# A change to a kernel

A Trainium2 kernel in raw Bass for eight cores. Each change is traced through the code before it is run; then its result is given, and at the end why.

## The inputs

From the reference program:

~~~python
kernel_name = 'mk_rec_standalone_d1_rec_r8_d2cd60'
_drawn_inputs = setup_inputs
def setup_inputs(seed: int=0):
    np.random.seed(seed)
    _w = jnp.asarray
    def _rec_inputs():
        import jax
        import jax.numpy as jnp
        _rk = jax.random.key(seed)
        r_inputs = -7.10856e-05 + 0.999911 * jax.random.normal(jax.random.fold_in(_rk, 1), (2048, 128, 128), jnp.float32)
        return r_inputs
    r_inputs = _rec_inputs()
    def _L0_rec_setup():
        import jax, jax.numpy as jnp
        import numpy as np
        BS, F, E = (512, 128, 128)
        A, NH = (128, 2)
        key = jax.random.key(seed)
        ks = jax.random.split(key, 12)
        s = 0.02
        return {'inputs': jax.random.normal(ks[0], (BS, F, E), dtype=jnp.float32), 'unary_w': jax.random.normal(ks[1], (NH, E), dtype=jnp.float32) * s, 'unary_b': jax.random.normal(ks[2], (NH,), dtype=jnp.float32) * s, 'wq_w': jax.random.normal(ks[3], (A, E), dtype=jnp.float32) * s, 'wq_b': jax.random.normal(ks[4], (A,), dtype=jnp.float32) * s, 'wk_w': jax.random.normal(ks[5], (A, E), dtype=jnp.float32) * s, 'wk_b': jax.random.normal(ks[6], (A,), dtype=jnp.float32) * s, 'wv_w': jax.random.normal(ks[7], (A, E), dtype=jnp.float32) * s, 'wv_b': jax.random.normal(ks[8], (A,), dtype=jnp.float32) * s, 'res_w': jax.random.normal(ks[9], (E, E), dtype=jnp.float32) * s, 'res_b': jax.random.normal(ks[10], (E,), dtype=jnp.float32) * s}
    _L0_rec_all = _L0_rec_setup()
    _L0_rec_in = {k: v for k, v in _L0_rec_all.items() if k in ('unary_w', 'unary_b', 'wq_w', 'wq_b', 'wk_w', 'wk_b', 'wv_w', 'wv_b', 'res_w', 'res_b')}
    del _L0_rec_all
    return {'r_inputs': r_inputs, 'L0_rec_unary_w': _L0_rec_in['unary_w'], 'L0_rec_unary_b': _L0_rec_in['unary_b'], 'L0_rec_wq_w': _L0_rec_in['wq_w'], 'L0_rec_wq_b': _L0_rec_in['wq_b'], 'L0_rec_wk_w': _L0_rec_in['wk_w'], 'L0_rec_wk_b': _L0_rec_in['wk_b'], 'L0_rec_wv_w': _L0_rec_in['wv_w'], 'L0_rec_wv_b': _L0_rec_in['wv_b'], 'L0_rec_res_w': _L0_rec_in['res_w'], 'L0_rec_res_b': _L0_rec_in['res_b']}
def setup_inputs(seed=0):
    import zlib
    import numpy as np
    out = dict(_drawn_inputs(seed))
    spreads = {}
    factors = {'L0_rec_unary_b': 200.0,
     'L0_rec_wq_w': 8.0,
     'L0_rec_wq_b': 8.0,
     'L0_rec_wk_w': 8.0,
     'L0_rec_wk_b': 8.0}
    for name, (base, spread) in spreads.items():
        noise = np.random.default_rng([zlib.crc32(name.encode()), seed]).standard_normal(out[name].shape)
        drawn = base * np.exp(spread * noise) if base else spread * noise
        out[name] = jnp.asarray(drawn.astype(out[name].dtype))
    for name, factor in factors.items():
        out[name] = (out[name] * factor).astype(out[name].dtype)
    return out
~~~

## The kernel

This version passes the check below.

~~~python
from contextlib import ExitStack
import concourse.bass as bass
from concourse import mybir
F32 = mybir.dt.float32
F32R = mybir.dt.float32r
ALU = mybir.AluOpType
ACT = mybir.ActivationFunctionType
AX = mybir.AxisListType
CORES = 8
GROUP = 4
SPAN = 8
QUERY, KEY = 0, 1
def attention_kernel(nc, x, w_qk, w_vru, b_qk, b_vru, out):
    GROUPS, E, _, F = x.shape
    A = w_qk.shape[2]
    VRU = w_vru.shape[1]
    VR = 2 * A
    NH = VRU - VR
    DPH = A // NH
    FH = F // NH
    N = NH * FH
    SPAN_BS = SPAN * GROUP
    INV_SQRT = float(DPH) ** -0.5
    assert NH == 2 and F == E == A == N == 128 and GROUPS % SPAN == 0
    assert INV_SQRT == 0.125
    def exists(t):
        return 0 <= t < GROUPS
    def wait(eng, sem, value):
        if value > 0:
            eng.wait_ge(sem, value)
    with ExitStack() as ctx:
        def sb(name, shape, dtype=F32):
            return ctx.enter_context(nc.sbuf_tensor(name, shape, dtype))
        BANK = 512
        def bank(name, banks=1):
            return ctx.enter_context(nc.psum_tensor(name, [128, banks * BANK], F32))
        def sem(name):
            return ctx.enter_context(nc.semaphore(name))
        X_RING, SPLIT_RING, VR_RING, QK_RING, V_RING, ATTN_RING, ROW_RING, OUT_RING = 6, SPAN + 3, SPAN + 6, 4, 4, 4, 4, 3
        ident = sb("ident", [128, 128])
        wqk = sb("wqk", [E, 2, A])
        wqk_hi = sb("wqk_hi", [E, 2, A], F32R)
        wqk_lo = sb("wqk_lo", [E, 2, A], F32R)
        wvru = sb("wvru", [E, VRU])
        wvru_hi = sb("wvru_hi", [E, VRU], F32R)
        wvru_lo = sb("wvru_lo", [E, VRU], F32R)
        w_mean = sb("w_mean", [E, 2, NH, DPH])
        bqk = sb("bqk", [A, NH, 2])
        b_centred = sb("b_centred", [A, 2])
        ones = sb("ones", [1, F])
        b_row = sb("b_row", [1, VRU])
        bvru = sb("bvru", [F, VRU])
        x_in = sb("x_in", [E, X_RING, GROUP, F])
        x_hi = sb("x_hi", [E, SPLIT_RING, GROUP, F], F32R)
        x_lo = sb("x_lo", [E, SPLIT_RING, GROUP, F], F32R)
        xsum = sb("xsum", [E, 2, NH, SPAN_BS])
        offset = sb("offset", [A, 2, 2, NH, SPAN_BS])
        vr = sb("vr", [F, VR_RING, 2 * NH, GROUP, DPH])
        v = sb("v", [N, V_RING, NH, GROUP, DPH])
        qk = sb("qk", [128, QK_RING, 2, GROUP, NH + 1, FH])
        neg_max = sb("neg_max", [N, 2, NH, GROUP])
        row_sum = sb("row_sum", [N, ROW_RING, NH, GROUP])
        row_inv = sb("row_inv", [N, ROW_RING, NH, GROUP])
        attn = sb("attn", [N, ATTN_RING, NH, GROUP, N])
        attn_t = sb("attn_t", [N, 2, GROUP, NH, N])
        o_sb = sb("o_sb", [F, OUT_RING, GROUP, A])
        u_logit = sb("u_logit", [F, 2, SPAN_BS, NH])
        u_neg_max = sb("u_neg_max", [SPAN_BS, NH])
        u_exp = sb("u_exp", [SPAN_BS, NH, F])
        u_sum = sb("u_sum", [SPAN_BS, NH])
        u_inv = sb("u_inv", [SPAN_BS, NH])
        u_soft = sb("u_soft", [SPAN_BS, NH, NH, FH])
        unary = sb("unary", [N, 2, NH, SPAN_BS])
        vru_banks = bank("vru_banks", 2)
        qk_bank = bank("qk_bank")
        s_banks = bank("s_banks", NH)
        t_banks = bank("t_banks", 2)
        o_bank = bank("o_bank")
        x_loaded = [sem(f"x_loaded{r}") for r in range(X_RING)]
        qk_crossed = [sem(f"qk_crossed{r}") for r in range(QK_RING)]
        v_crossed = [sem(f"v_crossed{r}") for r in range(V_RING // 2)]
        out_stored = [sem(f"out_stored{r}") for r in range(OUT_RING)]
        wvru_loaded, b_row_loaded = sem("wvru_loaded"), sem("b_row_loaded")
        wqk_loaded, bqk_loaded = sem("wqk_loaded"), sem("bqk_loaded")
        ones_ready, b_spread, bvru_ready = sem("ones_ready"), sem("b_spread"), sem("bvru_ready")
        wq_scaled, wqk_hi_ready = sem("wq_scaled"), sem("wqk_hi_ready")
        ident_zeroed, ident_ready = sem("ident_zeroed"), sem("ident_ready")
        constant_step = sem("constant_step")
        wvru_hi_ready, wvru_lo_ready, constants_ready = sem("wvru_hi_ready"), sem("wvru_lo_ready"), sem("constants_ready")
        hi_ready, lo_ready = sem("hi_ready"), sem("lo_ready")
        xsum_ready, xsum_share_ready = sem("xsum_ready"), sem("xsum_share_ready")
        mean_ready, offset_ready = sem("mean_ready"), sem("offset_ready")
        vru_ready, vru_copied = sem("vru_ready"), sem("vru_copied")
        qk_ready, qk_copied = sem("qk_ready"), sem("qk_copied")
        s_ready = sem("s_ready")
        max_ready, exp_done = sem("max_ready"), sem("exp_done")
        inv_ready = sem("inv_ready")
        attn_ready, attn_share_ready = sem("attn_ready"), sem("attn_share_ready")
        attn_t_ready, attn_t_copied = sem("attn_t_ready"), sem("attn_t_copied")
        attn_t_share_copied = sem("attn_t_share_copied")
        o_ready, o_copied = sem("o_ready"), sem("o_copied")
        u_turned, u_max_ready = sem("u_turned"), sem("u_max_ready")
        u_exp_done = sem("u_exp_done")
        u_inv_ready, u_soft_ready = sem("u_inv_ready"), sem("u_soft_ready")
        unary_turned, unary_copied = sem("unary_turned"), sem("unary_copied")
        first_bank = t_banks[:, 0:BANK]
        logits_turned = first_bank[0:SPAN_BS, 0:NH * F].rearrange("p (h n) -> p h n", h=NH)
        means = first_bank[:, 0:2 * NH * SPAN_BS].rearrange("p (w n) -> p w n", w=2)
        weights_turned = first_bank[:, 0:NH * SPAN_BS].rearrange("p (g b) -> p g b", g=NH)
        DMA = 16
        CONSTANTS = 5
        WARM, WARM_ON = 11, 2
        SHARED = 2
        FIRST = -SPAN - 1
        def span(t):
            return t // SPAN + 1
        def lanes(t):
            return slice(t % SPAN * GROUP, (t % SPAN + 1) * GROUP)
        def half(i):
            return slice(i * 64, (i + 1) * 64)
        def value_banks(u, pair):
            return s_banks if u < SPAN and pair == 1 else vru_banks
        def score_banks(c):
            return vru_banks if late(c) and c % 2 == 1 else s_banks
        def shared(c):
            return c >= GROUPS - SHARED
        def on_scalar(u):
            return u in (3, 5, 7, 9, 10, 11)
        def scalar_sums(u):
            return sum(on_scalar(w) for w in range(u + 1))
        def copied_by_vector(d, pair):
            return d in (GROUPS - 4, GROUPS - 3) or (d, pair) == (GROUPS - 1, 1)
        def wait_copied(eng, d, pair):
            if exists(d):
                so_far = [copied_by_vector(i // 2, i % 2) for i in range(2 * d + pair + 1)]
                if copied_by_vector(d, pair):
                    eng.wait_ge(attn_t_share_copied, sum(so_far))
                else:
                    eng.wait_ge(attn_t_copied, len(so_far) - sum(so_far))
        def late(c):
            return c + 2 >= GROUPS - SPAN
        block = ctx.enter_context(nc.Block())
        @block.sync
        def _(sp):
            def load(t):
                sp.dma_start(x_in[:, t % X_RING, :, :], x[t]).then_inc(x_loaded[t % X_RING], DMA)
            def token_values(t):
                sp.wait_ge(vru_copied, 2 * t + 4)
                wait(sp, o_ready, t - V_RING + 2)
                to, of = t % V_RING, t % VR_RING
                for g in range(NH):
                    for h in range(NH):
                        sp.dma_start(v[half(h), to:to + 2, g, :, :],
                                     vr[half(g), of:of + 2, h, :, :]).then_inc(v_crossed[to // 2], DMA)
            sp.dma_start(wvru[:, :], w_vru).then_inc(wvru_loaded, DMA)
            load(0)
            sp.dma_start(b_row[:, :], b_vru.unsqueeze(0)).then_inc(b_row_loaded, DMA)
            load(1)
            sp.dma_start(wqk[:, :, :], w_qk).then_inc(wqk_loaded, DMA)
            load(2)
            sp.dma_start(bqk[:, :, :], b_qk).then_inc(bqk_loaded, DMA)
            for t in range(3, X_RING):
                load(t)
            for s in range(FIRST, GROUPS + 5):
                e, ahead = s - 5, s + SPAN + X_RING
                if exists(s - 3) and s % 2 == 1:
                    token_values(s - 3)
                if exists(e):
                    sp.wait_ge(o_copied, e + 1)
                    sp.dma_start(out[e], o_sb[:, e % OUT_RING, :, :]).then_inc(out_stored[e % OUT_RING], DMA)
                if exists(s):
                    sp.wait_ge(qk_copied, 2 * s + 2)
                    sp.dma_start(qk[half(0), s % QK_RING, :, :, 1, :],
                                 qk[half(1), s % QK_RING, :, :, 0, :]).then_inc(qk_crossed[s % QK_RING], DMA)
                    sp.dma_start(qk[half(1), s % QK_RING, :, :, 1, :],
                                 qk[half(0), s % QK_RING, :, :, 2, :]).then_inc(qk_crossed[s % QK_RING], DMA)
                if ahead >= X_RING and exists(ahead):
                    sp.wait_ge(lo_ready, ahead - X_RING + 1)
                    wait(sp, xsum_ready, ahead - X_RING + 1 - scalar_sums(ahead - X_RING))
                    wait(sp, xsum_share_ready, scalar_sums(ahead - X_RING))
                    load(ahead)
            for r in range(OUT_RING):
                sp.wait_ge(out_stored[r], DMA * ((GROUPS - 1 - r) // OUT_RING + 1))
        @block.gpsimd
        def _(pool):
            nc.gpsimd.memset(ones[:, :], 1.0).then_inc(ones_ready, 1)
            nc.gpsimd.memset(ident[:, :], 0.0).then_inc(ident_zeroed, 1)
            pool.wait_ge(ident_zeroed, 1)
            nc.gpsimd.affine_select(out=ident[:, :], in_=ident[:, :], compare_op=ALU.not_equal, fill=1.0,
                                    base=0, pattern=[[-1, 128]], channel_multiplier=1).then_inc(ident_ready, 1)
            def low_part(a):
                pool.wait_ge(hi_ready, a + 1)
                nc.gpsimd.tensor_tensor(x_lo[:, a % SPLIT_RING, :, :], x_in[:, a % X_RING, :, :],
                                        x_hi[:, a % SPLIT_RING, :, :].bitcast(F32), ALU.subtract).then_inc(lo_ready, 1)
            def weights(c):
                if c % SPAN == 0:
                    pool.wait_ge(unary_copied, span(c))
                for g in range(NH - shared(c)):
                    pool.wait_ge(inv_ready, 2 * c + g + 1)
                    for b in range(GROUP):
                        at = c % SPAN * GROUP + b
                        last = nc.gpsimd.tensor_scalar(
                            attn[:, c % ATTN_RING, g, b, :], attn[:, c % ATTN_RING, g, b, :],
                            row_inv[:, c % ROW_RING, g, b:b + 1], unary[:, c // SPAN % 2, g, at:at + 1], ALU.mult, ALU.add)
                    last.then_inc(attn_ready, 1)
            def constants():
                pool.wait_ge(wqk_hi_ready, 1)
                for r in range(NH):
                    nc.gpsimd.tensor_tensor(w_mean[:, :, r, :], wqk[:, :, 0:DPH], wqk[:, :, DPH:A], ALU.add).then_inc(constants_ready, 1)
                nc.gpsimd.tensor_tensor(wqk_lo[:, :, :], wqk[:, :, :], wqk_hi[:, :, :].bitcast(F32), ALU.subtract).then_inc(constants_ready, 1)
                pool.wait_ge(bqk_loaded, DMA)
                nc.gpsimd.tensor_tensor(b_centred[:, :], bqk[:, 0, :], bqk[:, 1, :], ALU.subtract).then_inc(constant_step, 1)
                pool.wait_ge(constant_step, 1)
                nc.gpsimd.tensor_scalar(b_centred[:, QUERY:KEY], b_centred[:, QUERY:KEY], INV_SQRT / NH, None,
                                        ALU.mult).then_inc(constants_ready, 1)
                nc.gpsimd.tensor_scalar(b_centred[:, KEY:], b_centred[:, KEY:], 1.0 / NH, None, ALU.mult).then_inc(constants_ready, 1)
            for s in range(FIRST, GROUPS + 3):
                if exists(s + SPAN + 1):
                    low_part(s + SPAN + 1)
                if s == FIRST + 3:
                    constants()
                if exists(s - 3):
                    weights(s - 3)
        @block.scalar
        def _(act):
            def high_part(a):
                wait(act, qk_ready, 2 * (a - SPLIT_RING) + 2)
                act.wait_ge(x_loaded[a % X_RING], DMA * (a // X_RING + 1))
                nc.scalar.copy(x_hi[:, a % SPLIT_RING, :, :], x_in[:, a % X_RING, :, :]).then_inc(hi_ready, 1)
            def sums(u):
                for b in range(GROUP):
                    for g in range(NH):
                        at = u % SPAN * GROUP + b
                        if u < SPAN:
                            unused = attn[:, u // 2, g, b, 0:FH]
                        else:
                            unused = attn_t[:, (u - SPAN) // 2 % 2, b, g, half(u % 2)]
                        last = nc.scalar.activation(unused,
                                                    x_in[:, u % X_RING, b, g * FH:(g + 1) * FH], ACT.Copy,
                                                    accum_out=xsum[:, u // SPAN % 2, g, at:at + 1])
                last.then_inc(xsum_share_ready, 1)
            def attn_t_copy(d, pair):
                act.wait_ge(attn_t_ready, 2 * d + pair + 1)
                nc.scalar.copy(attn_t[:, d % 2, 2 * pair:2 * pair + 2, :, :].rearrange("p b g n -> p (b g n)"),
                               t_banks[:, pair * BANK:(pair + 1) * BANK]).then_inc(attn_t_copied, 1)
            def exponentials(c, g):
                act.wait_ge(max_ready, 2 * c + g + 1)
                for b in range(GROUP):
                    last = nc.scalar.activation(
                        attn[:, c % ATTN_RING, g, b, :], score_banks(c)[:, g * BANK + b * N:g * BANK + (b + 1) * N], ACT.Exp,
                        bias=neg_max[:, c % 2, g, b:b + 1], scale=1.0, accum_out=row_sum[:, c % ROW_RING, g, b:b + 1])
                last.then_inc(exp_done, 1)
            for s in range(FIRST, GROUPS):
                a, c, t = s + SPAN + 1, s - 3, s - 4
                if exists(a):
                    high_part(a)
                    if on_scalar(a):
                        sums(a)
                if s == FIRST + 2:
                    act.wait_ge(wqk_loaded, DMA)
                    nc.scalar.mul(wqk[:, QUERY, :], wqk[:, QUERY, :], INV_SQRT).then_inc(wq_scaled, 1)
                    act.wait_ge(wq_scaled, 1)
                    nc.scalar.copy(wqk_hi[:, :, :], wqk[:, :, :]).then_inc(wqk_hi_ready, 1)
                if s % SPAN == 1 and exists(s):
                    act.wait_ge(u_max_ready, span(s))
                    for h in range(NH):
                        nc.scalar.activation(u_exp[:, h, :], logits_turned[:, h, :], ACT.Exp,
                                             bias=u_neg_max[:, h:h + 1], scale=1.0,
                                             accum_out=u_sum[:, h:h + 1]).then_inc(u_exp_done, 1)
                if exists(c):
                    exponentials(c, 0)
                    exponentials(c, 1)
                if exists(t):
                    attn_t_copy(t, 0)
                    attn_t_copy(t, 1)
            for c in (GROUPS - 3, GROUPS - 2, GROUPS - 1):
                exponentials(c, 0)
                exponentials(c, 1)
            attn_t_copy(GROUPS - 2, 0)
            attn_t_copy(GROUPS - 2, 1)
            attn_t_copy(GROUPS - 1, 0)
        @block.vector
        def _(dve):
            dve.wait_ge(wvru_loaded, DMA)
            nc.vector.tensor_copy(wvru_hi[:, :], wvru[:, :]).then_inc(wvru_hi_ready, 1)
            dve.wait_ge(wvru_hi_ready, 1)
            nc.vector.tensor_tensor(wvru_lo[:, :], wvru[:, :], wvru_hi[:, :].bitcast(F32), ALU.subtract).then_inc(wvru_lo_ready, 1)
            dve.wait_ge(b_spread, 1)
            nc.vector.tensor_copy(bvru[:, :], qk_bank[:, 0:VRU]).then_inc(bvru_ready, 1)
            dve.wait_ge(bvru_ready, 1)
            def centre(s, which):
                dve.wait_ge(qk_ready, 2 * s + which + 1)
                nc.vector.tensor_tensor(
                    qk[:, s % QK_RING, which, :, 0:NH + 1:2, :].rearrange("p b g f -> p g b f"),
                    qk_bank[:, :].rearrange("p (b g f) -> p g b f", b=GROUP, g=NH),
                    offset[:, s // SPAN % 2, which, :, lanes(s)].unsqueeze(3).broadcast_to([A, NH, GROUP, FH]),
                    ALU.add).then_inc(qk_copied, 1)
            def sums(u):
                dve.wait_ge(x_loaded[u % X_RING], DMA * (u // X_RING + 1))
                nc.vector.tensor_reduce(xsum[:, u // SPAN % 2, :, lanes(u)].rearrange("p g b -> p b g"),
                                        x_in[:, u % X_RING, :, :].rearrange("p b (g f) -> p b g f", g=NH),
                                        AX.X, ALU.add).then_inc(xsum_ready, 1)
            def values(u, pair):
                dve.wait_ge(vru_ready, 2 * u + pair + 1)
                by_bank = value_banks(u, pair)[:, :].rearrange("p (k n) -> p k n", k=2)
                batches = slice(2 * pair, 2 * pair + 2)
                nc.vector.tensor_tensor(
                    vr[:, u % VR_RING, :, batches, :].rearrange("p c b d -> p b c d"),
                    by_bank[:, :, 0:VR].rearrange("p k (c d) -> p k c d", d=DPH),
                    bvru[:, 0:VR].rearrange("p (c d) -> p c d", d=DPH).unsqueeze(1).broadcast_to([F, 2, 2 * NH, DPH]),
                    ALU.add)
                at = u % SPAN * GROUP + 2 * pair
                nc.vector.tensor_tensor(
                    u_logit[:, u // SPAN % 2, at:at + 2, :], by_bank[:, :, VR:VRU],
                    bvru[:, VR:VRU].unsqueeze(1).broadcast_to([F, 2, NH]), ALU.add).then_inc(vru_copied, 1)
            def maxima(c):
                dve.wait_ge(s_ready, c + 1)
                for g in range(NH):
                    nc.vector.tensor_reduce(neg_max[:, c % 2, g, :],
                                            score_banks(c)[:, g * BANK:(g + 1) * BANK].rearrange("p (b n) -> p b n", b=GROUP),
                                            AX.X, ALU.max, negate=True).then_inc(max_ready, 1)
            def inverse(c, g):
                dve.wait_ge(exp_done, 2 * c + g + 1)
                nc.vector.reciprocal(row_inv[:, c % ROW_RING, g, :], row_sum[:, c % ROW_RING, g, :]).then_inc(inv_ready, 1)
            def weights(c, g):
                dve.wait_ge(inv_ready, 2 * c + g + 1)
                for b in range(GROUP):
                    at = c % SPAN * GROUP + b
                    last = nc.vector.tensor_scalar(
                        attn[:, c % ATTN_RING, g, b, :], attn[:, c % ATTN_RING, g, b, :],
                        row_inv[:, c % ROW_RING, g, b:b + 1], unary[:, c // SPAN % 2, g, at:at + 1], ALU.mult, ALU.add)
                last.then_inc(attn_share_ready, 1)
            def output(d):
                dve.wait_ge(o_ready, d + 1)
                wait(dve, out_stored[d % OUT_RING], DMA * (d // OUT_RING))
                nc.vector.tensor_tensor(
                    o_sb[:, d % OUT_RING, :, :].rearrange("p b (h d) -> p b h d", h=NH),
                    o_bank[:, :].rearrange("p (b h d) -> p b h d", b=GROUP, h=NH),
                    vr[:, d % VR_RING, NH:2 * NH, :, :].rearrange("p h b d -> p b h d"),
                    ALU.add).then_inc(o_copied, 1)
            def attn_t_copy(d, pair):
                dve.wait_ge(attn_t_ready, 2 * d + pair + 1)
                nc.vector.tensor_copy(attn_t[:, d % 2, 2 * pair:2 * pair + 2, :, :].rearrange("p b g n -> p (b g n)"),
                                      t_banks[:, pair * BANK:(pair + 1) * BANK]).then_inc(attn_t_share_copied, 1)
            for s in range(FIRST, GROUPS):
                u, c, d = s + SPAN, s - 3, s - 5
                j = s % SPAN
                if j == 1 and exists(s):
                    dve.wait_ge(u_turned, span(s))
                    nc.vector.tensor_reduce(u_neg_max[:, :], logits_turned,
                                            AX.X, ALU.max, negate=True).then_inc(u_max_ready, 1)
                if j == 3 and exists(s):
                    dve.wait_ge(unary_turned, span(s))
                    nc.vector.tensor_copy(unary[:, s // SPAN % 2, :, :], weights_turned).then_inc(unary_copied, 1)
                if exists(c):
                    maxima(c)
                if j == 0 and exists(s):
                    dve.wait_ge(mean_ready, span(s))
                    wait(dve, qk_copied, 2 * (s - SPAN))
                    nc.vector.scalar_tensor_tensor(
                        offset[:, s // SPAN % 2, :, :, :].rearrange("p w g b -> p w (g b)"),
                        means,
                        -1.0 / N,
                        b_centred[:, :].unsqueeze(2).broadcast_to([A, 2, NH * SPAN_BS]),
                        ALU.mult, ALU.add).then_inc(offset_ready, 1)
                if exists(d):
                    output(d)
                if exists(s):
                    wait(dve, offset_ready, span(s))
                    centre(s, QUERY)
                if exists(c):
                    inverse(c, 0)
                if exists(u):
                    values(u, 0)
                if s == 0:
                    sums(u)
                if exists(s) and exists(u + 1) and not on_scalar(u + 1):
                    sums(u + 1)
                if exists(c):
                    inverse(c, 1)
                if exists(s):
                    centre(s, KEY)
                if exists(u):
                    values(u, 1)
                if j == 1 and exists(s):
                    dve.wait_ge(u_exp_done, 2 * span(s))
                    nc.vector.reciprocal(u_inv[:, :], u_sum[:, :]).then_inc(u_inv_ready, 1)
                    dve.wait_ge(u_inv_ready, span(s))
                    nc.vector.tensor_tensor(
                        u_soft[:, :, :, :].rearrange("p g h f -> p h g f"),
                        u_exp[:, :, :].rearrange("p h (g f) -> p h g f", g=NH),
                        u_inv[:, :].unsqueeze(2).unsqueeze(3).broadcast_to([SPAN_BS, NH, NH, FH]), ALU.mult,
                    ).then_inc(u_soft_ready, 1)
                if s < -1 and not on_scalar(u + 1):
                    sums(u + 1)
            a, b, c, d = range(GROUPS - 4, GROUPS)
            maxima(b)
            output(a - 1)
            attn_t_copy(a, 0)
            inverse(b, 0)
            attn_t_copy(a, 1)
            maxima(c)
            inverse(b, 1)
            maxima(d)
            output(a)
            inverse(c, 0)
            attn_t_copy(b, 0)
            attn_t_copy(b, 1)
            inverse(c, 1)
            weights(c, 1)
            inverse(d, 0)
            output(b)
            inverse(d, 1)
            weights(d, 1)
            output(c)
            attn_t_copy(d, 1)
            output(d)
        @block.tensor
        def _(pe):
            pe.wait_ge(ident_ready, 1)
            for _ in range(WARM):
                nc.tensor.matmul(t_banks[:, 0:N], ident[:, :], ident[:, :], start=True, stop=True)
            pe.wait_ge(ones_ready, 1)
            pe.wait_ge(b_row_loaded, DMA)
            nc.tensor.matmul(qk_bank[:, 0:VRU], ones[:, :], b_row[:, :], start=True, stop=True).then_inc(b_spread, 1)
            for _ in range(WARM_ON):
                nc.tensor.matmul(t_banks[:, 0:N], ident[:, :], ident[:, :], start=True, stop=True)
            pe.wait_ge(wvru_lo_ready, 1)
            def project(s, which):
                wait(pe, qk_copied, 2 * s + which)
                if s == 0 and which == QUERY:
                    pe.wait_ge(bvru_ready, 1)
                hi, lo = (part[:, s % SPLIT_RING, :, :].rearrange("p b f -> p (b f)") for part in (x_hi, x_lo))
                nc.tensor.matmul(qk_bank[:, :], wqk_lo[:, which, :], hi, start=True, stop=False)
                nc.tensor.matmul(qk_bank[:, :], wqk_hi[:, which, :], lo, start=False, stop=False)
                nc.tensor.matmul(qk_bank[:, :], wqk_hi[:, which, :], hi, start=False, stop=True).then_inc(qk_ready, 1)
            def values(u, pair):
                wait(pe, lo_ready, u + 1)
                wait(pe, vru_copied, 2 * u + pair - (u < SPAN))
                for k in range(2):
                    to = value_banks(u, pair)[:, k * BANK:k * BANK + VRU]
                    hi, lo = (part[:, u % SPLIT_RING, 2 * pair + k, :] for part in (x_hi, x_lo))
                    nc.tensor.matmul(to, lo, wvru_hi[:, :], start=True, stop=False)
                    nc.tensor.matmul(to, hi, wvru_lo[:, :], start=False, stop=False)
                    last = nc.tensor.matmul(to, hi, wvru_hi[:, :], start=False, stop=True)
                last.then_inc(vru_ready, 1)
            def scores(c):
                pe.wait_ge(qk_crossed[c % QK_RING], 2 * DMA * (c // QK_RING + 1))
                if late(c):
                    pe.wait_ge(vru_copied, 2 * GROUPS)
                wait(pe, exp_done, 2 * (c - late(c - 1)))
                for b in range(GROUP):
                    for g in range(NH):
                        q, k = (qk[half(g), c % QK_RING, which, b, g:g + 2, :].rearrange("p h f -> p (h f)") for which in (QUERY, KEY))
                        last = nc.tensor.matmul(score_banks(c)[:, g * BANK + b * N:g * BANK + (b + 1) * N], q, k,
                                                start=True, stop=True)
                last.then_inc(s_ready, 1)
            def turn_attn(d, pair):
                shares = max(0, d - (GROUPS - SHARED) + 1)
                pe.wait_ge(attn_ready, 2 * d + 2 - shares)
                wait(pe, attn_share_ready, shares)
                wait_copied(pe, d - 1, pair)
                if pair == 0:
                    first_bank_read(d + 4)
                for b in range(2):
                    for g in range(NH):
                        at = pair * BANK + (b * NH + g) * N
                        last = nc.tensor.transpose(t_banks[:, at:at + N], attn[:, d % ATTN_RING, g, 2 * pair + b, :],
                                                   ident[:, :])
                last.then_inc(attn_t_ready, 1)
            def first_bank_read(s):
                if exists(s) and s % SPAN == 0:
                    pe.wait_ge(offset_ready, span(s))
                if exists(s) and s % SPAN == 1:
                    pe.wait_ge(u_exp_done, 2 * span(s))
                if exists(s) and s % SPAN == 3:
                    pe.wait_ge(unary_copied, span(s))
            def weighted(d):
                pe.wait_ge(v_crossed[d % V_RING // 2], NH * NH * DMA * (d // V_RING + 1))
                wait(pe, o_copied, d)
                for b in range(GROUP):
                    if b % 2 == 0:
                        wait_copied(pe, d, b // 2)
                    for h in range(NH):
                        for g in range(NH):
                            last = nc.tensor.matmul(
                                o_bank[half(g), b * A + h * DPH:b * A + (h + 1) * DPH],
                                attn_t[:, d % 2, b, g, h * FH:(h + 1) * FH], v[:, d % V_RING, g, b, :],
                                start=True, stop=True)
                last.then_inc(o_ready, 1)
            for s in range(FIRST, GROUPS):
                u, c, t, d = s + SPAN, s - 3, s - 4, s - 5
                j = s % SPAN
                if exists(c):
                    scores(c)
                if exists(d):
                    weighted(d)
                if exists(s):
                    project(s, QUERY)
                if exists(u):
                    values(u, 0)
                if exists(t):
                    turn_attn(t, 0)
                    turn_attn(t, 1)
                if exists(s):
                    project(s, KEY)
                if exists(u):
                    values(u, 1)
                if s == -1:
                    pe.wait_ge(constants_ready, CONSTANTS)
                if j == SPAN - 1 and exists(u):
                    pe.wait_ge(xsum_ready, u + 1 - scalar_sums(u))
                    wait(pe, xsum_share_ready, scalar_sums(u))
                    wait_copied(pe, t, 0)
                    for which in (QUERY, KEY):
                        last = nc.tensor.matmul(
                            means[:, which, :],
                            w_mean[:, which, :, :].rearrange("p r d -> p (r d)"),
                            xsum[:, u // SPAN % 2, :, :].rearrange("p g b -> p (g b)"), start=True, stop=True)
                    last.then_inc(mean_ready, 1)
                if j == 0 and exists(s):
                    pe.wait_ge(vru_copied, 2 * (s + SPAN))
                    pe.wait_ge(offset_ready, span(s))
                    wait_copied(pe, t, 0)
                    for h in range(NH):
                        last = nc.tensor.transpose(logits_turned[:, h, :],
                                                   u_logit[:, s // SPAN % 2, :, h], ident[:, :])
                    last.then_inc(u_turned, 1)
                if j == 2 and exists(s):
                    pe.wait_ge(u_soft_ready, span(s))
                    pe.wait_ge(u_exp_done, 2 * span(s))
                    wait_copied(pe, t, 0)
                    for g in range(NH):
                        last = nc.tensor.transpose(weights_turned[:, g, :],
                                                   u_soft[:, g, :, :].rearrange("p h f -> p (h f)"),
                                                   ident[0:SPAN_BS, 0:SPAN_BS])
                    last.then_inc(unary_turned, 1)
            a, b, c, d = range(GROUPS - 4, GROUPS)
            scores(b)
            weighted(a - 1)
            turn_attn(a, 0)
            turn_attn(a, 1)
            scores(c)
            scores(d)
            weighted(a)
            turn_attn(b, 0)
            turn_attn(b, 1)
            weighted(b)
            turn_attn(c, 0)
            turn_attn(c, 1)
            weighted(c)
            turn_attn(d, 0)
            turn_attn(d, 1)
            weighted(d)
def kernel(r_inputs, L0_rec_unary_w, L0_rec_unary_b, L0_rec_wq_w, L0_rec_wq_b, L0_rec_wk_w, L0_rec_wk_b,
           L0_rec_wv_w, L0_rec_wv_b, L0_rec_res_w, L0_rec_res_b):
    import numpy as np
    import concourse.bacc as bacc
    from concourse.bass_utils import run_bass_kernel_spmd
    BS, F, E = r_inputs.shape
    A = L0_rec_wq_w.shape[0]
    groups = BS // CORES // GROUP
    x = np.asarray(r_inputs).reshape(CORES, groups, GROUP, F, E).transpose(0, 1, 4, 2, 3)
    b_own = np.stack([np.asarray(L0_rec_wq_b), np.asarray(L0_rec_wk_b)], axis=1)
    shared = {
        "w_qk": np.stack([np.asarray(L0_rec_wq_w).T, np.asarray(L0_rec_wk_w).T], axis=1),
        "w_vru": np.concatenate([np.asarray(w).T for w in (L0_rec_wv_w, L0_rec_res_w, L0_rec_unary_w)], axis=1),
        "b_qk": np.stack([b_own, np.concatenate([b_own[A // 2:], b_own[:A // 2]], axis=0)], axis=1),
        "b_vru": np.concatenate([np.asarray(b) for b in (L0_rec_wv_b, L0_rec_res_b, L0_rec_unary_b)], axis=0),
    }
    shared = {name: np.ascontiguousarray(a) for name, a in shared.items()}
    in_maps = [{"x": np.ascontiguousarray(x[core])} | shared for core in range(CORES)]
    nc = bacc.Bacc("TRN2", target_bir_lowering=False, num_devices=1)
    args = [nc.dram_tensor(name, a.shape, F32, kind="ExternalInput").ap() for name, a in in_maps[0].items()]
    args.append(nc.dram_tensor("out", (groups, F, GROUP, A), F32, kind="ExternalOutput").ap())
    attention_kernel(nc, *args)
    r = run_bass_kernel_spmd(nc, in_maps, core_ids=list(range(CORES)))
    out = np.stack([r.results[core]["out"] for core in range(CORES)])
    return np.ascontiguousarray(out.transpose(0, 1, 3, 2, 4)).reshape(BS, F, A)
~~~

## The check

Each version is built for the chip and then run in the instruction-level simulator with its race detector on. The run must end, and the outputs must be finite and agree with the reference within bounds. A version can fail by a data race, a semaphore race, a deadlock, NaN or inf, wrong values, a read of memory that it has not written, or a refusal by the build. The simulator fills memory that was never written with NaN and refuses most reads of bytes that still belong to an earlier tile. The race detector takes semaphore waits and drains, with what follows from them, as order. Queue order serves between TensorE's matmuls and transposes, except in the row-tile case below; on another engine it does not order a compute instruction's write after an earlier compute instruction's read, whatever the distance. It also counts as data races, when nothing orders them, two engines on one PSUM bank and 32-partition quadrant, reads included; two matmuls from different row tiles of one tiling mode into one bank and quadrant; and two Pool instructions in which different Q7 cores both read or both write the same 16 partitions, the cores being counted from each operand's start partition. A wait on an engine's compute instruction covers its earlier compute instructions. Most reads of SBUF or PSUM bytes last written under another tensor's name are refused, padding included.

## Change 1, to the kernel above

~~~diff
--- before.py
+++ after.py
@@ -82,6 +82,7 @@
         out_stored = [sem(f"out_stored{r}") for r in range(OUT_RING)]
         wvru_loaded, b_row_loaded = sem("wvru_loaded"), sem("b_row_loaded")
         wqk_loaded, bqk_loaded = sem("wqk_loaded"), sem("bqk_loaded")
+        warm_ready = sem("warm_ready")
         ones_ready, b_spread, bvru_ready = sem("ones_ready"), sem("b_spread"), sem("bvru_ready")
         wq_scaled, wqk_hi_ready = sem("wq_scaled"), sem("wqk_hi_ready")
         ident_zeroed, ident_ready = sem("ident_zeroed"), sem("ident_ready")
@@ -99,6 +100,7 @@
         attn_t_ready, attn_t_copied = sem("attn_t_ready"), sem("attn_t_copied")
         attn_t_share_copied = sem("attn_t_share_copied")
         o_ready, o_copied = sem("o_ready"), sem("o_copied")
+        o_half_ready, o_half_copied = sem("o_half_ready"), sem("o_half_copied")
         u_turned, u_max_ready = sem("u_turned"), sem("u_max_ready")
         u_exp_done = sem("u_exp_done")
         u_inv_ready, u_soft_ready = sem("u_inv_ready"), sem("u_soft_ready")
@@ -109,7 +111,7 @@
         weights_turned = first_bank[:, 0:NH * SPAN_BS].rearrange("p (g b) -> p g b", g=NH)
         DMA = 16
         CONSTANTS = 5
-        WARM, WARM_ON = 11, 2
+        WARM, WARM_ON = 9, 3
         SHARED = 2
         FIRST = -SPAN - 1
         def span(t):
@@ -125,7 +127,7 @@
         def shared(c):
             return c >= GROUPS - SHARED
         def on_scalar(u):
-            return u in (3, 5, 7, 9, 10, 11)
+            return u in (1, 3, 5, 7, 9, 10, 11)
         def scalar_sums(u):
             return sum(on_scalar(w) for w in range(u + 1))
         def copied_by_vector(d, pair):
@@ -137,6 +139,8 @@
                     eng.wait_ge(attn_t_share_copied, sum(so_far))
                 else:
                     eng.wait_ge(attn_t_copied, len(so_far) - sum(so_far))
+        def output_bank(d, b):
+            return qk_bank if d == GROUPS - 1 and b >= GROUP // 2 else o_bank
         def late(c):
             return c + 2 >= GROUPS - SPAN
         block = ctx.enter_context(nc.Block())
@@ -153,19 +157,18 @@
                         sp.dma_start(v[half(h), to:to + 2, g, :, :],
                                      vr[half(g), of:of + 2, h, :, :]).then_inc(v_crossed[to // 2], DMA)
             sp.dma_start(wvru[:, :], w_vru).then_inc(wvru_loaded, DMA)
-            load(0)
-            sp.dma_start(b_row[:, :], b_vru.unsqueeze(0)).then_inc(b_row_loaded, DMA)
-            load(1)
-            sp.dma_start(wqk[:, :, :], w_qk).then_inc(wqk_loaded, DMA)
-            load(2)
-            sp.dma_start(bqk[:, :, :], b_qk).then_inc(bqk_loaded, DMA)
-            for t in range(3, X_RING):
+            for t in range(X_RING):
                 load(t)
             for s in range(FIRST, GROUPS + 5):
                 e, ahead = s - 5, s + SPAN + X_RING
                 if exists(s - 3) and s % 2 == 1:
                     token_values(s - 3)
-                if exists(e):
+                if e == GROUPS - 1:
+                    sp.wait_ge(o_half_copied, 1)
+                    sp.dma_start(out[e, :, 0:2, :], o_sb[:, e % OUT_RING, 0:2, :]).then_inc(out_stored[e % OUT_RING], DMA)
+                    sp.wait_ge(o_copied, e + 1)
+                    sp.dma_start(out[e, :, 2:GROUP, :], o_sb[:, e % OUT_RING, 2:GROUP, :]).then_inc(out_stored[e % OUT_RING], DMA)
+                elif exists(e):
                     sp.wait_ge(o_copied, e + 1)
                     sp.dma_start(out[e], o_sb[:, e % OUT_RING, :, :]).then_inc(out_stored[e % OUT_RING], DMA)
                 if exists(s):
@@ -180,7 +183,7 @@
                     wait(sp, xsum_share_ready, scalar_sums(ahead - X_RING))
                     load(ahead)
             for r in range(OUT_RING):
-                sp.wait_ge(out_stored[r], DMA * ((GROUPS - 1 - r) // OUT_RING + 1))
+                sp.wait_ge(out_stored[r], DMA * ((GROUPS - 1 - r) // OUT_RING + 1 + ((GROUPS - 1) % OUT_RING == r)))
         @block.gpsimd
         def _(pool):
             nc.gpsimd.memset(ones[:, :], 1.0).then_inc(ones_ready, 1)
@@ -217,7 +220,7 @@
             for s in range(FIRST, GROUPS + 3):
                 if exists(s + SPAN + 1):
                     low_part(s + SPAN + 1)
-                if s == FIRST + 3:
+                if s == FIRST + 6:
                     constants()
                 if exists(s - 3):
                     weights(s - 3)
@@ -250,6 +253,9 @@
                         attn[:, c % ATTN_RING, g, b, :], score_banks(c)[:, g * BANK + b * N:g * BANK + (b + 1) * N], ACT.Exp,
                         bias=neg_max[:, c % 2, g, b:b + 1], scale=1.0, accum_out=row_sum[:, c % ROW_RING, g, b:b + 1])
                 last.then_inc(exp_done, 1)
+            act.dma_start(b_row[:, :], b_vru.unsqueeze(0)).then_inc(b_row_loaded, DMA)
+            act.dma_start(wqk[:, :, :], w_qk).then_inc(wqk_loaded, DMA)
+            act.dma_start(bqk[:, :, :], b_qk).then_inc(bqk_loaded, DMA)
             for s in range(FIRST, GROUPS):
                 a, c, t = s + SPAN + 1, s - 3, s - 4
                 if exists(a):
@@ -281,6 +287,7 @@
             attn_t_copy(GROUPS - 1, 0)
         @block.vector
         def _(dve):
+            nc.vector.memset(o_sb[:, 0, 0, :], 0.0).then_inc(warm_ready, 1)
             dve.wait_ge(wvru_loaded, DMA)
             nc.vector.tensor_copy(wvru_hi[:, :], wvru[:, :]).then_inc(wvru_hi_ready, 1)
             dve.wait_ge(wvru_hi_ready, 1)
@@ -330,14 +337,18 @@
                         attn[:, c % ATTN_RING, g, b, :], attn[:, c % ATTN_RING, g, b, :],
                         row_inv[:, c % ROW_RING, g, b:b + 1], unary[:, c // SPAN % 2, g, at:at + 1], ALU.mult, ALU.add)
                 last.then_inc(attn_share_ready, 1)
-            def output(d):
-                dve.wait_ge(o_ready, d + 1)
+            def output(d, pair=None):
+                if pair == 0:
+                    dve.wait_ge(o_half_ready, 1)
+                else:
+                    dve.wait_ge(o_ready, d + 1)
                 wait(dve, out_stored[d % OUT_RING], DMA * (d // OUT_RING))
+                batches = slice(0, GROUP) if pair is None else slice(2 * pair, 2 * pair + 2)
                 nc.vector.tensor_tensor(
-                    o_sb[:, d % OUT_RING, :, :].rearrange("p b (h d) -> p b h d", h=NH),
-                    o_bank[:, :].rearrange("p (b h d) -> p b h d", b=GROUP, h=NH),
-                    vr[:, d % VR_RING, NH:2 * NH, :, :].rearrange("p h b d -> p b h d"),
-                    ALU.add).then_inc(o_copied, 1)
+                    o_sb[:, d % OUT_RING, batches, :].rearrange("p b (h d) -> p b h d", h=NH),
+                    output_bank(d, batches.stop - 1 if pair else 0)[:, :].rearrange("p (b h d) -> p b h d", b=GROUP, h=NH)[:, batches, :, :],
+                    vr[:, d % VR_RING, NH:2 * NH, batches, :].rearrange("p h b d -> p b h d"),
+                    ALU.add).then_inc(o_half_copied if pair == 0 else o_copied, 1)
             def attn_t_copy(d, pair):
                 dve.wait_ge(attn_t_ready, 2 * d + pair + 1)
                 nc.vector.tensor_copy(attn_t[:, d % 2, 2 * pair:2 * pair + 2, :, :].rearrange("p b g n -> p (b g n)"),
@@ -363,13 +374,15 @@
                         -1.0 / N,
                         b_centred[:, :].unsqueeze(2).broadcast_to([A, 2, NH * SPAN_BS]),
                         ALU.mult, ALU.add).then_inc(offset_ready, 1)
-                if exists(d):
+                if exists(d) and exists(u):
                     output(d)
                 if exists(s):
                     wait(dve, offset_ready, span(s))
                     centre(s, QUERY)
                 if exists(c):
                     inverse(c, 0)
+                if exists(d) and not exists(u):
+                    output(d)
                 if exists(u):
                     values(u, 0)
                 if s == 0:
@@ -396,35 +409,37 @@
             a, b, c, d = range(GROUPS - 4, GROUPS)
             maxima(b)
             output(a - 1)
-            attn_t_copy(a, 0)
             inverse(b, 0)
-            attn_t_copy(a, 1)
             maxima(c)
             inverse(b, 1)
+            attn_t_copy(a, 0)
+            attn_t_copy(a, 1)
             maxima(d)
+            inverse(c, 0)
             output(a)
-            inverse(c, 0)
             attn_t_copy(b, 0)
             attn_t_copy(b, 1)
             inverse(c, 1)
+            inverse(d, 0)
             weights(c, 1)
-            inverse(d, 0)
-            output(b)
             inverse(d, 1)
             weights(d, 1)
+            output(b)
+            attn_t_copy(d, 1)
             output(c)
-            attn_t_copy(d, 1)
-            output(d)
+            output(d, 0)
+            output(d, 1)
         @block.tensor
         def _(pe):
-            pe.wait_ge(ident_ready, 1)
+            pe.wait_ge(warm_ready, 1)
             for _ in range(WARM):
-                nc.tensor.matmul(t_banks[:, 0:N], ident[:, :], ident[:, :], start=True, stop=True)
+                nc.tensor.matmul(t_banks[:, 0:N], o_sb[:, 0, 0, :], o_sb[:, 0, 0, :], start=True, stop=True)
             pe.wait_ge(ones_ready, 1)
             pe.wait_ge(b_row_loaded, DMA)
             nc.tensor.matmul(qk_bank[:, 0:VRU], ones[:, :], b_row[:, :], start=True, stop=True).then_inc(b_spread, 1)
             for _ in range(WARM_ON):
-                nc.tensor.matmul(t_banks[:, 0:N], ident[:, :], ident[:, :], start=True, stop=True)
+                nc.tensor.matmul(t_banks[:, 0:N], o_sb[:, 0, 0, :], o_sb[:, 0, 0, :], start=True, stop=True)
+            pe.wait_ge(ident_ready, 1)
             pe.wait_ge(wvru_lo_ready, 1)
             def project(s, which):
                 wait(pe, qk_copied, 2 * s + which)
@@ -481,10 +496,12 @@
                 for b in range(GROUP):
                     if b % 2 == 0:
                         wait_copied(pe, d, b // 2)
+                    if d == GROUPS - 1 and b == GROUP // 2:
+                        last.then_inc(o_half_ready, 1)
                     for h in range(NH):
                         for g in range(NH):
                             last = nc.tensor.matmul(
-                                o_bank[half(g), b * A + h * DPH:b * A + (h + 1) * DPH],
+                                output_bank(d, b)[half(g), b * A + h * DPH:b * A + (h + 1) * DPH],
                                 attn_t[:, d % 2, b, g, h * FH:(h + 1) * FH], v[:, d % V_RING, g, b, :],
                                 start=True, stop=True)
                 last.then_inc(o_ready, 1)
@@ -493,10 +510,12 @@
                 j = s % SPAN
                 if exists(c):
                     scores(c)
-                if exists(d):
+                if exists(d) and (exists(u) or not exists(s)):
                     weighted(d)
                 if exists(s):
                     project(s, QUERY)
+                if exists(d) and exists(s) and not exists(u):
+                    weighted(d)
                 if exists(u):
                     values(u, 0)
                 if exists(t):
@@ -538,9 +557,9 @@
             a, b, c, d = range(GROUPS - 4, GROUPS)
             scores(b)
             weighted(a - 1)
+            scores(c)
             turn_attn(a, 0)
             turn_attn(a, 1)
-            scores(c)
             scores(d)
             weighted(a)
             turn_attn(b, 0)
@@ -548,9 +567,9 @@
             weighted(b)
             turn_attn(c, 0)
             turn_attn(c, 1)
-            weighted(c)
             turn_attn(d, 0)
             turn_attn(d, 1)
+            weighted(c)
             weighted(d)
 def kernel(r_inputs, L0_rec_unary_w, L0_rec_unary_b, L0_rec_wq_w, L0_rec_wq_b, L0_rec_wk_w, L0_rec_wk_b,
            L0_rec_wv_w, L0_rec_wv_b, L0_rec_res_w, L0_rec_res_b):
~~~

### Trace

1. Hunks in order.
- New semaphores `warm_ready`, `o_half_ready` and `o_half_copied`.
- `WARM, WARM_ON` become 9 and 3.
- `on_scalar` gains 1, which touches `xsum`, `attn` slot 0 and the two xsum counts.
- New `output_bank`: group 63, batches 2 and 3, go to `qk_bank`.
- SP: the `b_row`, `wqk` and `bqk` loads leave; the last store is split in two; the final `out_stored` wait changes.
- Pool: `constants()` runs at FIRST+6.
- ACT issues the three constant loads.
- DVE: memset of `o_sb[:, 0, 0, :]`; `output` takes a pair; `output` sits later in steps without `u`; the tail is reordered.
- PE: warm matmuls read `o_sb`; the `ident_ready` wait moves; `weighted` signals half way and moves; the tail is reordered.

GROUPS is 2048/8/4 = 64.

2. Warm-up. Are the `o_sb` bytes written before PE reads them? `nc.vector.memset(o_sb[:, 0, 0, :], 0.0).then_inc(warm_ready, 1)` meets `pe.wait_ge(warm_ready, 1)`, and the operand is [128,128] F32 in SBUF, legal for TensorE. The next writer of those bytes is `output(0)`, which waits `o_ready` 1 from a later PE matmul, so the warm reads and the memset are both before it. `ident` is first used in transposes, after the moved `ident_ready` wait.

3. Constant loads on ACT. PE still waits `b_row_loaded`, ACT waits `wqk_loaded` at s=-7, and Pool waits `bqk_loaded`. Each semaphore has one DMA. The Trainium skill's DMA page lets SP and ACT both issue hardware-generated DMAs. No wait was lost with the moved lines.

4. `on_scalar(1)`. DVE formerly summed u=1 at s=-8; now `not on_scalar(u + 1)` skips it, and ACT does it at a=1 after `high_part(1)` waits `x_loaded[1]`. `unused` is `attn[:, 0, ...]`, as u//2 = 0; u=3, 5, 7 use slots 1, 2, 3.
- DVE sums 0, 2, 4, 6 in the first span. PE at u=7 waits `xsum_ready` 8-4 = 4 and share 4. Both are reached.
- load(7) waits `lo_ready` 2, `xsum_ready` 2-1 = 1 and share 1, so slot 1 of `x_in` is free of its ACT reader.
- load(6) waits `xsum_ready` 1, given by `sums(0)` at s=-9.
- `exponentials(0)` overwrites attn slot 0 after max, scores, centre, offset and mean, and the mean waits share 4: ordered.
- DVE's `sums(17)` overwrites ACT's u=1 cells after the first offset, which waited `mean_ready`: ordered.

5. `constants()` at s=-3. Can Pool reach it? Before it comes `low_part(6)`, needing `hi_ready` 7; ACT gives that at s=-3, and load(6) needs only the first trip. `wqk_hi_ready` comes from ACT at s=-7. PE waits `constants_ready` 5 (2+1+1+1) at s=-1, after `values(7, 1)`, which needs `lo_ready` 8 from Pool at s=-2 and not the constants. `w_mean`, `wqk_lo` and `b_centred` are first read after that wait, the last through `mean_ready`. No cycle.

6. Steps 56 to 63, where u does not exist. PE runs scores(s-3), project(s,Q), weighted(s-5), turn(s-4), project(s,K). DVE runs maxima(s-3), any offset, centre(s,Q), inverse(s-3,0), output(s-5).
- s=56: project(56,Q) needs `qk_copied` 112, already given; centre needs that project; inverse(53,0) needs ACT exps(53), which need maxima(53). Weighted(51) needs `o_copied` 51 and ACT's copies from step 55. `project(56,K)` needs 113, from a centre that precedes output. turn(52) waits offset 8, issued before centre. Both engines advance.
- s=63 goes the same way with d=58. SP's store of e at step s waits the output of DVE's same step, and neither that output nor the centre needs SP's step s.
- Copies of t go to slot t%2, read by weighted(t-2), which PE issues before turn(t). `attn_t_ready` covers it.

7. Tail orders (a..d = 60..63).
PE: S61, W59, S62, T60, S63, W60, T61, W61, T62, T63, W62, W63.
DVE: M61, O59, I61.0, M62, I61.1, C60, M63, I62.0, O60, C61, I62.1, I63.0, weights62, I63.1, weights63, O61, C63.1, O62, O63.0, O63.1.
ACT: E61, E62, E63, C62, C63.0.
Deadlock?
- S62 needs `exp_done` 2·61 = 122 (E60, in the loop). M62 follows.
- T60 needs `attn_ready` 122 from Pool, which needs I60.1, in the loop. C60 follows.
- S63 needs 124 = E61, from M61. M63 follows.
- W60 needs O59 and C60. O60 follows. T61 needs Pool weights(61), from I61.1, and C60. C61 follows.
- E63 needs M63, so I63 can finish. T62 needs `attn_ready` 125 and share 1; T63 needs 126, share 2 and ACT's C62.
- W61 needs C61 and O60, then O61. W62 needs O61 and C62, then O62. W63 needs O62, C63.0 and C63.1.
Every wait is met by something earlier in its queue.

8. Tail hazards.
- S62 before T60: E62 writes attn slot 2, last read by T58 in the loop. E63 writes slot 3, read by T59.
- `row_inv` slots 2 and 3 were read by Pool for 58 and 59, proved done by T58 and T59 before S62 and S63.
- `neg_max[0]` by M62: E60 was waited by inverse(60,1). `neg_max[1]` by M63: E61 by I61.1.
- `weights(c, 1)` waits `inv_ready` 126. In DVE order 125, 126, 127 are I62.0, I62.1, I63.0, so 126 is I62.1.
- T63 before W62: C63 writes `attn_t` slot 1, last read by W61, before T63. W62 reads slot 0.
- T63 overwrites each t bank only after `wait_copied(62, pair)`.
- S63 writes `vru_banks` after E61; E62 reads `s_banks`.

9. Split of group 63. At b=2, `last` is still batch 1's final matmul and gains only `o_half_ready`; it is created before the wait is emitted, and no printed line forbids a later increment on it. Batches 2 and 3 write `qk_bank` columns 256 to 511.
Is `qk_bank` free? Its last reader is centre(63,KEY). PE's explicit project wait reaches only 127, but W63 waits `o_copied` 63, from O62 on DVE, after that centre. A wait on an engine's compute instruction covers earlier compute instructions of that engine, so it is ordered.
O63.0 reads `o_bank` while PE writes `qk_bank`: different banks, as the PSUM page's collision rule in the Trainium skill requires. O63.1 waits `o_ready` 64 and takes `output_bank(63, 3)`, `qk_bank`. Shapes are [128,2,2,64] on all operands, with one PSUM input each.

10. Stores. Slot 0 holds e=0..60 in 21 stores, so O63 waits 336. Two half stores bring 368; the final wait is 16·(21+1+1) = 368. For r=1 and 2 it is 336. O63.1's repeat wait of 336 may meet DMA 22's increments, but the value was reached before that DMA could be issued, through O63.0. The first half store reads batches 0:2 while O63.1 writes 2:4: disjoint. DRAM halves are disjoint and [128,2,128].

11. Weighing. No fault was found. The riskiest new access is W63 into `qk_bank` behind centre(63,KEY), closed by `wait(pe, o_copied, d)` with d=63. The remaining doubt is the late increment on `last` and the repeated 336 wait. The forecast is that the version passes.

Verdict before the run: it passes the check (chance of passing: 88 in 100).

### Result

The version passed the check. It also gave the right result on a Trainium2 chip.

## Why change 1 passed

A near version failed with a data race:

~~~text
PsumBankConflict: PSUM bank conflict (core 0): DVE READ(o_bank) and the earlier PE WRITE(o_bank) both use PSUM bank 7, partitions 0-31, and nothing orders them: the earlier instruction is PE instruction #3260 and engine DVE is only synchronized with PE instructions through #3253.
Prior Instruction I-8707 :  PE Matmult out=[dt.float32@o_bank_set+448:[[512, 64], [1, 64]]] in=[dt.float32@v_set+1728:[[2048, 128], [1, 64]], dt.float32@attn_t_set+1856:[[2048, 128], [1, 64]]] start_tensor_calc=True stop_tensor_calc=True tile_size=(128, 64) tile_position=(0, 0) 
[cut]
~~~

From that version to this one:

~~~diff
--- before.py
+++ after.py
@@ -140,4 +140,6 @@
                 else:
                     eng.wait_ge(attn_t_copied, len(so_far) - sum(so_far))
+        def output_bank(d, b):
+            return qk_bank if d == GROUPS - 1 and b >= GROUP // 2 else o_bank
         def late(c):
             return c + 2 >= GROUPS - SPAN
@@ -345,5 +347,5 @@
                 nc.vector.tensor_tensor(
                     o_sb[:, d % OUT_RING, batches, :].rearrange("p b (h d) -> p b h d", h=NH),
-                    o_bank[:, :].rearrange("p (b h d) -> p b h d", b=GROUP, h=NH)[:, batches, :, :],
+                    output_bank(d, batches.stop - 1 if pair else 0)[:, :].rearrange("p (b h d) -> p b h d", b=GROUP, h=NH)[:, batches, :, :],
                     vr[:, d % VR_RING, NH:2 * NH, batches, :].rearrange("p h b d -> p b h d"),
                     ALU.add).then_inc(o_half_copied if pair == 0 else o_copied, 1)
@@ -500,5 +502,5 @@
                         for g in range(NH):
                             last = nc.tensor.matmul(
-                                o_bank[half(g), b * A + h * DPH:b * A + (h + 1) * DPH],
+                                output_bank(d, b)[half(g), b * A + h * DPH:b * A + (h + 1) * DPH],
                                 attn_t[:, d % 2, b, g, h * FH:(h + 1) * FH], v[:, d % V_RING, g, b, :],
                                 start=True, stop=True)
~~~

The place most easily broken is the split of the last group. Of TensorE, `output(d, 0)` for group 63 waits only `o_half_ready`, which the last matmul of batch 1 raises. VectorE then reads `o_bank` batches 0 and 1 while TensorE may still be issuing batches 2 and 3.

In the near version all four batches wrote `o_bank`. Its message shows the conflict: DVE READ(o_bank) against a PE write at `o_bank_set+448`. As 448 = 3·128 + 64, that is batch 3, h = 1; tile position (0, 0) gives g = 0. It is the seventh of the eight matmuls after the half signal, which fits DVE being synchronized through #3253 and the write being #3260. Columns differ, but the rule, in the check's text and the message, goes by bank and 32-partition quadrant.

Here `return qk_bank if d == GROUPS - 1 and b >= GROUP // 2 else o_bank` sends batches 2 and 3 to another bank. The new bank is free: `wait(pe, o_copied, d)` with d = 63 needs output(62), which follows centre(63, KEY), the last reader of `qk_bank`, on VectorE. `output(d, 1)` waits `o_ready` 64 before reading `qk_bank`. The conflict counts on silicon too: the Trainium skill's PSUM page states that a collision is per bank and quadrant and raises a hardware error. The near version on a chip: not run.

The trace in hindsight. The forecast was right. Step 9 decided it: different banks for O63.0's read and the second half's writes, and `qk_bank` freed through `o_copied` 63. The recount agrees: project's explicit wait reaches 127, 63 outputs precede weighted(63), and slot 0 needs 16·23 = 368. One clause of step 5 is inexact: `values(7, 1)` does depend on the constants through Pool's queue, because `low_part(7)` at s=-2, which raises `lo_ready` to 8, comes behind `constants()` at s=-3. Its conclusion stands, since `constants()` waits only `wqk_hi_ready`, `bqk_loaded` and Pool's own `constant_step`, none of which needs that step of PE. The pass settles, for the checker, the increment put on `last` after the wait and the repeated wait for 336. The chip result is given separately as right.

To carry over. When a consumer is let in half way through a group of matmuls, check that the matmuls still to come write another PSUM bank or quadrant than the one being read, or wait for that read, and that any new bank is ordered after its last reader, as by a wait here.
